# A change to a kernel

A Trainium2 kernel in raw Bass. Each change is traced through the code before it is run; then its result is given, and at the end why.

## The inputs

The reference program's inputs, by name, type and shape:

~~~text
L0_attn_hidden_states: float32 [4, 512, 512]
L0_attn_wq: float32 [512, 512]
L0_attn_bq: float32 [512]
L0_attn_wk: float32 [512, 512]
L0_attn_bk: float32 [512]
L0_attn_wv: float32 [512, 512]
L0_attn_bv: float32 [512]
L0_attn_wl: float32 [512, 512]
L0_attn_bl: float32 [512]
L0_ffn_w1: float32 [1376, 512]
L0_ffn_w2: float32 [1376, 512]
L0_ffn_w3: float32 [512, 1376]
~~~

## The kernel

This version passes the check below. Parts that the changes do not touch are left out, as marked.

~~~python
from contextlib import ExitStack
import numpy as np
import concourse.bass as bass
from concourse import mybir
F32 = mybir.dt.float32
F32R = mybir.dt.float32r
BF16 = mybir.dt.bfloat16
ALU = mybir.AluOpType
ACT = mybir.ActivationFunctionType
AX = mybir.AxisListType
P = 128
NF4 = np.array([-1.0, -0.6961928009986877, -0.5250730514526367, -0.39491748809814453,
                -0.28444138169288635, -0.18477343022823334, -0.09105003625154495, 0.0,
                0.07958029955625534, 0.16093020141124725, 0.24611230194568634,
                0.33791524171829224, 0.44070982933044434, 0.5626170039176941,
                0.7229568362236023, 1.0], dtype=np.float32)
BOUNDS = (NF4[:-1] + NF4[1:]) * np.float32(0.5)
LEVELS = len(BOUNDS)
QBLOCK = 64
EPS = 1e-5
TINY = 1.2e-38
STEEP = float(2.0 ** 64)
def level_bound(i):
    b = BOUNDS[i]
    return float(b if NF4[i + 1] > 0 else np.nextafter(b, np.float32(2.0), dtype=np.float32))
def layer_kernel(nc, x, wq, bq, wk, bk, wv, bv, w1, w2, w3, out):
    B, S, E = x.shape
    T = B * S
    KC = E // P
    H, D = 32, 16
    HID = w1.shape[0]
    NJ = -(-HID // P)
    HLAST = HID - (NJ - 1) * P
    TB = 256
    NB = T // TB
    NT = TB // P
    Q4 = 4
    TI = TB // Q4
    GI = 16
    NG = TI // GI
    Q_TERMS = [0, 0, 0, 1, 1, 2]
    K_TERMS = [0, 1, 2, 0, 1, 0]
    KS = D * len(Q_TERMS)
    JA = 5
    J_OF = [range(JA), range(JA, NJ)]
    BLOCKS_A = JA * P * E // (P * QBLOCK)
    BLOCKS_B = (HID - JA * P) * E // (P * QBLOCK)
    BLOCKS_3 = HID * E // (P * QBLOCK)
    NA, N_B, N3 = (-(-b // NB) for b in (BLOCKS_A, BLOCKS_B, BLOCKS_3))
    NJH = max(len(js) for js in J_OF)
    QN = 2 * NA + N3
    FA, FB = NA * QBLOCK, N_B * QBLOCK
    LATE = 2
    FIRST_B = (5, 4, 6)
    N_CONST = 5
    NY, NYF, NYB = 3, 2, 3
    xf = x.rearrange("b s e -> (b s) e")
    of = out.rearrange("b s e -> (b s) e")
    flat = [w.rearrange("a b -> (a b)") for w in (w1, w2, w3)]
    qk_d = nc.dram_tensor("qk_parts", [2, 3, E, T], BF16, kind="Internal").ap()
    v_d = nc.dram_tensor("v_feature_major", [E, T], F32, kind="Internal").ap()
    xT_d = nc.dram_tensor("x_feature_major", [E, T], F32, kind="Internal").ap()
    ctx_d = nc.dram_tensor("context_feature_major", [E, T], F32, kind="Internal").ap()
    x1_d = nc.dram_tensor("x1_feature_major", [E, T], F32, kind="Internal").ap()
    dq_d = nc.dram_tensor("dequantised", [3, HID * E], F32, kind="Internal").ap()
    def features(t, t0, n=TB):
        return t.rearrange("(c p) t -> p c t", p=P)[:, :, bass.ds(t0, n)]
    with ExitStack() as both, ExitStack() as first:
        def sb(name, shape, dt, stack=first):
            return stack.enter_context(nc.sbuf_tensor(name, shape, dt))
        def sem(name):
            return both.enter_context(nc.semaphore(name))
        def bank(name, n):
            return both.enter_context(nc.psum_tensor(name, [P, n, 512], F32))
        ident = sb("ident", [P, P], F32, both)
        ident_r = sb("ident_r", [P, P], F32R, both)
        unit = sb("unit", [P, QN], F32, both)
        half_neg = sb("half_neg", [P, NT], F32, both)
        bound_b = sb("bound_b", [P, LEVELS], F32, both)
        part = sb("part", [P, T // P, E], F32, both)
        def in_part(lo, hi):
            return part[:, lo:hi].rearrange("p a e -> p (a e)")
        ctx = in_part(0, 4)[0:Q4 * D].rearrange("p (h i) -> p h i", h=H)
        y1 = in_part(4, 6).rearrange("p (c t) -> p c t", c=KC)
        ctxT = in_part(6, 8).rearrange("p (c t) -> p c t", c=KC)
        diag1 = in_part(8, 9)[:, 0:NT * P].rearrange("p (k m) -> p k m", k=NT)
        mean1 = in_part(8, 9)[:, NT * P:NT * P + TB]
        ve1 = in_part(9, 10)[:, 0:NT]
        rstd1 = in_part(9, 10)[:, NT:2 * NT]
        ones = in_part(9, 10)[:, P:2 * P]
        mean_w = in_part(9, 10)[:, 2 * P:3 * P]
        vT = in_part(10, 12).rearrange("p (c t) -> p c t", c=KC)
        x_tok = part[:, 12:14]
        xT = in_part(14, 16).rearrange("p (c t) -> p c t", c=KC)
        first_b = in_part(10, 16)
        fb_w, fb_acc = first_b[:, 0:2 * FB], first_b[:, 2 * FB:4 * FB]
        fb_y = first_b[:, 4 * FB:(4 + 2 * NYF) * FB].rearrange("p (y f) -> p y f", y=NYF)
        w_h = sb("w_h", [P, 3, KC, E], F32R)
        w_l = sb("w_l", [P, 3, KC, E], F32R)
        bias = sb("bias", [P, 3, KC], F32)
        x_h = sb("x_h", [P, KC, TB], F32R)
        x_l = sb("x_l", [P, KC, TB], F32R)
        qk = sb("qk", [P, 2, KC, TB], F32)
        qk_part = sb("qk_part", [P, 2, 3, KC * TB], BF16)
        q_st = sb("q_st", [KS, H, TB], BF16)
        k_st = sb("k_st", [KS, H, TB], BF16)
        v_bd = sb("v_bd", [P, Q4, D, TI], F32)
        prob2 = sb("prob2", [P, 2, TI, H], F32)
        prob, probT = prob2[:, 0], prob2[:, 1]
        smax = sb("smax", [P, TI], F32)
        ssum = sb("ssum", [P, TI], F32)
        srec = sb("srec", [P, TI], F32)
        sq1 = ctxT
        nf_raw = sb("nf_raw", [P, QN * QBLOCK], F32)
        nf_w = sb("nf_w", [P, QN * QBLOCK], F32)
        nf_acc = sb("nf_acc", [P, QN * QBLOCK], F32)
        nf_y = sb("nf_y", [P, NY, QN * QBLOCK], F32)
        nf_max = sb("nf_max", [P, QN], F32)
        nf_den = sb("nf_den", [P, QN], F32)
        nf_rec = sb("nf_rec", [P, QN], F32)
        nf_scale = sb("nf_scale", [P, QN], F32)
        wst = prob2[:].rearrange("p a i h -> p a (i h)").rearrange("p a (m e) -> p a m e", e=E)
        first.close()
        f1_h = sb("f1_h", [P, 2, KC, NJ * P], F32R, both)
        f1_l = sb("f1_l", [P, 2, KC, NJ * P], F32R, both)
        f3_h = sb("f3_h", [P, NJ, E], F32R, both)
        f3_l = sb("f3_l", [P, NJ, E], F32R, both)
        NS = 5
        stg = sb("stg", [P, NS + 1, KC, P], F32, both)
        x1 = sb("x1", [P, KC, TB], F32, both)
        x1_h = sb("x1_h", [P, KC, TB], F32R, both)
        x1_l = sb("x1_l", [P, KC, TB], F32R, both)
        silu = sb("silu", [P, 2, TB], F32, both)
        hid = silu
        hid_h = sb("hid_h", [P, NJH, TB], F32R, both)
        hid_l = sb("hid_l", [P, NJH, TB], F32R, both)
        nb_w = sb("nb_w", [P, 2 * FB], F32, both)
        rest = stg[:].rearrange("p s c k -> p (s c k)")
        nb_y = rest[:, 0:NYB * 2 * FB].rearrange("p (y f) -> p y f", y=NYB)
        nb_acc = rest[:, NYB * 2 * FB:(NYB + 1) * 2 * FB]
        o_tok = rest[:, 0:NT * E].rearrange("p (k e) -> p k e", k=NT)
        nb_max = sb("nb_max", [P, 2 * N_B], F32, both)
        nb_den = sb("nb_den", [P, 2 * N_B], F32, both)
        nb_scale = sb("nb_scale", [P, 2 * N_B], F32, both)
        nb_rec = sb("nb_rec", [P, 2 * N_B], F32, both)
        st6 = sb("st6", [P, 2, 6], F32, both)
        mv = sb("mv", [P, 2, 2], F32, both)
        ve2 = sb("ve2", [P, 2], F32, both)
        rstd2 = sb("rstd2", [P, 2], F32, both)
        nmr2 = sb("nmr2", [P, 2], F32, both)
        ps_t = bank("ps_t", 2)
        ps_a = bank("ps_a", 2)
        ps_s = bank("ps_s", 2)
        ps_c = bank("ps_c", 2)
        s_const = sem("s_const")
        s_identr = sem("s_identr")
        s_bias = sem("s_bias")
        s_wload = [sem(f"s_wload{i}") for i in range(3)]
        s_wtr = sem("s_wtr")
        s_wh = sem("s_wh")
        s_wl = sem("s_wl")
        s_x = sem("s_x")
        s_xtr = sem("s_xtr")
        s_xT = sem("s_xT")
        s_xh = sem("s_xh")
        s_xl = sem("s_xl")
        s_proj = sem("s_proj")
        s_evac = sem("s_evac")
        s_part_h = sem("s_part_h")
        s_part_r = sem("s_part_r")
        s_part_m = sem("s_part_m")
        s_part_l = sem("s_part_l")
        s_st_q = sem("s_st_q")
        s_st_k = sem("s_st_k")
        s_st_v = sem("s_st_v")
        s_st_xT = sem("s_st_xT")
        s_ld_stack = sem("s_ld_stack")
        s_ld_v = sem("s_ld_v")
        s_score = sem("s_score")
        s_smax = sem("s_smax")
        s_ssub = sem("s_ssub")
        s_exp = sem("s_exp")
        s_ssum = sem("s_ssum")
        s_srec = sem("s_srec")
        s_norm = sem("s_norm")
        s_probT = sem("s_probT")
        s_pv = sem("s_pv")
        s_ctx = sem("s_ctx")
        s_st_ctx = sem("s_st_ctx")
        s_ld_ln = sem("s_ld_ln")
        s_y = sem("s_y")
        s_mean = sem("s_mean")
        s_mean_sb = sem("s_mean_sb")
        s_cen = sem("s_cen")
        s_sq = sem("s_sq")
        s_var = sem("s_var")
        s_ve = sem("s_ve")
        s_rstd = sem("s_rstd")
        s_diag = sem("s_diag")
        s_spread = sem("s_spread")
        s_spread_sb = sem("s_spread_sb")
        s_x1 = sem("s_x1")
        s_st_x1 = sem("s_st_x1")
        s_nld = sem("s_nld")
        s_nmax = sem("s_nmax")
        s_nden = sem("s_nden")
        s_nrec = sem("s_nrec")
        s_nscale = sem("s_nscale")
        s_nnorm = sem("s_nnorm")
        s_ny = sem("s_ny")
        s_nacc = sem("s_nacc")
        s_ndq = sem("s_ndq")
        s_nst = sem("s_nst")
        s_bld = sem("s_bld")
        s_bmax = sem("s_bmax")
        s_bden = sem("s_bden")
        s_brec = sem("s_brec")
        s_bnorm = sem("s_bnorm")
        s_bscale = sem("s_bscale")
        s_by = sem("s_by")
        s_bacc = sem("s_bacc")
        s_bdq = sem("s_bdq")
        s_bst = sem("s_bst")
        s_stg = [sem(f"s_stg{i}") for i in range(NS + 1)]
        s_pad = sem("s_pad")
        s_ftr = sem("s_ftr")
        s_fh = sem("s_fh")
        s_fl = sem("s_fl")
        s_x1ld = sem("s_x1ld")
        s_x1h = sem("s_x1h")
        s_x1l = sem("s_x1l")
        s_gu = sem("s_gu")
        s_silu = sem("s_silu")
        s_hid = sem("s_hid")
        s_hh = sem("s_hh")
        s_hl = sem("s_hl")
        s_down = sem("s_down")
        s_part = sem("s_part")
        s_sum = sem("s_sum")
        s_bn = sem("s_bn")
        s_mv = sem("s_mv")
        s_ve2 = sem("s_ve2")
        s_rstd2 = sem("s_rstd2")
        s_nmr2 = sem("s_nmr2")
        s_o = sem("s_o")
        s_out = [sem(f"s_out{k}") for k in range(NT)]
        def wait(eng, s, value):
            if not (isinstance(value, int) and value <= 0):
                eng.wait_ge(s, value)
        def waits(eng, *pairs):
            for s, v in pairs:
                if not isinstance(v, int):
                    eng.compute_val(v)
            for s, v in pairs:
                wait(eng, s, v)
        def hold(eng, s, value):
            eng.wait_ge(s_const, N_CONST)
            wait(eng, s, value)
        def phase_1_over(eng):
            eng.wait_ge(s_st_x1, 16 * NB)
            eng.wait_ge(s_nst, 3 * 16 * NB)
        def attention_over(eng):
            eng.wait_ge(s_pv, NG * NB)
            eng.wait_ge(s_nst, 3 * 16 * NB)
        def first_block(n):
            return isinstance(n, int) and n == 0
        def iterations(eng, body, between=lambda: None):
            body(0, True, False, False)
            body(1, True, True, False)
            with eng.Fori(2, NB) as n:
                body(n, True, True, True)
            body(NB, False, True, True)
            body(NB + 1, False, False, True, between)
        def start_of(n, count, blocks):
            lap = count * NB - blocks
            return 0 if isinstance(n, int) and n == 0 else (n * count - lap) * QBLOCK
        def rows_view(t, lo, hi):
            return t[lo * E:hi * E].rearrange("(p f) -> p f", p=P)
        PARTS = [(rows_view(flat[w], 0, hi), rows_view(dq_d[w], 0, hi), blocks, count, col)
                 for w, hi, blocks, count, col in ((0, JA * P, BLOCKS_A, NA, 0), (1, JA * P, BLOCKS_A, NA, FA),
                                                   (2, HID, BLOCKS_3, N3, 2 * FA))]
        PARTS_B = [(rows_view(flat[w], JA * P, HID), rows_view(dq_d[w], JA * P, HID), w * FB) for w in range(2)]
        def blocks_of(t):
            return t.rearrange("p (b k) -> p b k", k=QBLOCK)
        def slice_buffers(n):
            return (fb_w, fb_acc, fb_y, NYF) if isinstance(n, int) and n == 0 else (nb_w[:], nb_acc, nb_y, NYB)
        def gu(j):
            return (ps_a, ps_s)[(j // 2) % 2][:, j % 2]
# ... lines 289 to 307 left out
        def prep_bank(i):
            return ps_s[:, i % 2] if i % 4 < 2 else ps_a[:, i % 2]
# ... lines 310 to 315 left out
            def token(v):
                if not isinstance(v, int):
                    for size in (1, 2, 4):
                        sp.compute_val(v * size)
                return v
            def places(n):
                at = [start_of(n, count, blocks) for _, _, blocks, count, _ in PARTS]
                for v in at:
                    if not isinstance(v, int):
                        sp.compute_val(v * 4)
                return at
            def load_x(n):
                t0 = token(n * TB)
                wait(sp, s_xtr, n)
                sp.dma_start(x_tok[:], xf[bass.ds(t0, TB), :].rearrange("(k p) e -> p k e", p=P)
                             ).then_inc(s_x, 16)
            def load_slice(n):
                at = places(n)
                wait(sp, s_nnorm, n)
                for w, (src, _, _, count, col) in enumerate(PARTS):
                    sp.dma_start(nf_raw[:, col:col + count * QBLOCK],
                                 src[:, bass.ds(at[w], count * QBLOCK)]).then_inc(s_nld, 16)
# ... lines 338 to 341 left out
                def token(v):
                    if not known:
                        for size in (1, 2, 4):
                            sp.compute_val(v * size)
                    return v
# ... lines 347 to 433 left out
            def known(n):
                return isinstance(n, int)
            def offset(v):
                if not known(v):
                    sp.compute_val(v * 4)
                return v
            def load_x1(half, n):
                t0 = offset(n * TB)
                wait(sp, s_x1l, NB * half + n)
                sp.dma_start(x1[:], features(x1_d, t0)).then_inc(s_x1ld, 16)
            def load_slice_b(n):
                at = offset(start_of(n, N_B, BLOCKS_B))
                if not (known(n) and n == 1):
                    wait(sp, s_by, LEVELS * n)
                for src, _, col in PARTS_B:
                    sp.dma_start(slice_buffers(n)[0][:, col:col + FB], src[:, bass.ds(at, FB)]).then_inc(s_bld, 16)
            def store_slice(n):
                at = offset(start_of(n, N_B, BLOCKS_B))
                wait(sp, s_bdq, n + 1)
                for _, dst, col in PARTS_B:
                    sp.dma_start(dst[:, bass.ds(at, FB)], slice_buffers(n)[1][:, col:col + FB]).then_inc(s_bst, 16)
            def store(n):
                for k in range(NT):
                    t0 = offset(n * TB + k * P)
                    wait(sp, s_o, NT * n + k + 1)
                    sp.dma_start(of[bass.ds(t0, P), :], o_tok[:, k]).then_inc(s_out[k], 16)
            def begin():
                attention_over(sp)
                load_slice_b(0)
                load_x1(0, 0)
                stage(2 * NS)
# ... lines 465 to 518 left out
                def rest(i):
                    v = qk[:, i].rearrange("p c t -> p (c t)")
                    pool.wait_ge(s_part_h, 2 * n + i + 1)
                    pool.tensor_tensor(v, v, qk_part[:, i, 0], ALU.subtract).then_inc(s_part_r, 1)
                def low(i):
                    pool.wait_ge(s_part_m, 2 * n + i + 1)
                    pool.tensor_tensor(qk_part[:, i, 2], qk[:, i].rearrange("p c t -> p (c t)"),
                                       qk_part[:, i, 1], ALU.subtract).then_inc(s_part_l, 1)
# ... lines 527 to 550 left out
            def keep_scale_b(n):
                pool.wait_ge(s_bmax, n + 1)
                wait(pool, s_bdq, n)
                pool.tensor_tensor(nb_scale[:], nb_max[:], unit[:, 0:2 * N_B], ALU.mult).then_inc(s_bscale, 1)
            def dequantise_b(n):
                pool.wait_ge(s_bscale, n + 1)
                pool.wait_ge(s_bacc, LEVELS * (n + 1))
                v = blocks_of(slice_buffers(n)[1])
                pool.tensor_tensor(v, v, nb_scale[:].unsqueeze(2).to_broadcast([P, 2 * N_B, QBLOCK]), ALU.mult
                                   ).then_inc(s_bdq, 1)
            def low(half, n):
                nj = len(J_OF[half])
                done = len(J_OF[0]) * NB * half + nj * n
                for j in range(nj):
                    pool.wait_ge(s_hh, done + j + 1)
                    if j == 0:
                        wait(pool, s_down, NT * (NB * half + n))
                    pool.tensor_tensor(hid_l[:, j], hid[:, j % 2], hid_h[:, j].bitcast(F32), ALU.subtract
                                       ).then_inc(s_hl, 1)
            def split(half, n):
                before = len(J_OF[0]) * NB * half + len(J_OF[half]) * (n + 1)
                pool.wait_ge(s_x1h, NB * half + n + 2)
                wait(pool, s_gu, before)
                pool.tensor_tensor(x1_l[:], x1[:], x1_h[:].bitcast(F32), ALU.subtract).then_inc(s_x1l, 1)
            def rstd(n):
                for k in range(NT):
                    pool.wait_ge(s_ve2, NT * n + k + 1)
                    pool.tensor_tensor(rstd2[:, k:k + 1], ve2[:, k:k + 1], half_neg[:, 0:1], ALU.pow
                                       ).then_inc(s_rstd2, 1)
            def begin():
                keep_scale_b(0)
                split(0, -1)
            iterations(pool, body, begin)
            dequantise_b(0)
            def ffn(half, n, last=False):
                if not half and not last:
                    keep_scale_b(n + 1)
                low(half, n)
                if not (half and last):
                    split(half, n)
                if not half and not last:
                    dequantise_b(n + 1)
                if half:
                    rstd(n)
# ... lines 595 to 603 left out
        def _(act):
            act.wait_ge(s_const, N_CONST + 1 + LEVELS)
            act.activation(ident_r[:], ident[:], ACT.Copy).then_inc(s_identr, 1)
            def cut_x(n):
                wait(act, s_st_xT, 16 * n)
                act.wait_ge(s_xtr, n + 1)
                act.activation(xT[:].rearrange("p c t -> p (c t)"), ps_t[:].rearrange("p a b -> p (a b)"),
                               ACT.Copy).then_inc(s_xT, 1)
                act.wait_ge(s_xT, n + 1)
                wait(act, s_proj, 6 * n)
                act.activation(x_h[:], xT[:], ACT.Copy).then_inc(s_xh, 1)
# ... lines 615 to 621 left out
                def steep(lo, hi, unit):
                    for i in range(lo, hi):
                        if i == 0:
                            act.wait_ge(s_nnorm, unit + 1)
                        at = LEVELS * unit + i
                        wait(act, s_nacc, at - NY + 1)
                        act.activation(nf_y[:, i % NY], nf_w[:], ACT.Identity,
                                       bias=bound_b[:, i:i + 1], scale=STEEP).then_inc(s_ny, 1)
                step = [0]
                def some(k):
                    hi = min(step[0] + k, LEVELS - LATE)
                    steep(step[0], hi, n)
                    step[0] = hi
                def exp(g):
                    if att:
                        act.wait_ge(s_ssub, NG * (n - 1) + g + 1)
                        act.activation(prob[:, g * GI:(g + 1) * GI], prob[:, g * GI:(g + 1) * GI], ACT.Exp,
                                       scale=1.0 / float(np.sqrt(np.float32(D)))).then_inc(s_exp, 1)
# ... lines 640 to 651 left out
                    def middle(i):
                        act.wait_ge(s_part_r, 2 * n + i + 1)
                        act.activation(qk_part[:, i, 1], qk[:, i].rearrange("p c t -> p (c t)"), ACT.Copy
                                       ).then_inc(s_part_m, 1)
# ... lines 656 to 685 left out
                def out_of_psum(ready, copied):
                    if ln:
                        act.wait_ge(ready, n - 1)
                        act.activation(mean1, ps_t[:, 0, 0:TB], ACT.Copy).then_inc(copied, 1)
# ... lines 690 to 711 left out
            def prepare(stages):
                lo = prep_at[0]
                prep_at[0] = hi = min(lo + stages, len(prep))
                for i in range(lo, hi):
                    w, j = prep[i]
                    act.wait_ge(s_ftr, i + 1)
                    src = prep_bank(i)
                    if w < 2:
                        dst, src = f1_h[:, w, :, j * P:(j + 1) * P], src.rearrange("p (c k) -> p c k", c=KC)
                    else:
                        dst = f3_h[:, j]
                    act.activation(dst, src, ACT.Copy).then_inc(s_fh, 1)
            step_b = [0]
            def steep_b(steps, n):
                w, _, y, ring = slice_buffers(n)
                for i in range(step_b[0], min(step_b[0] + steps, LEVELS)):
                    if i == 0:
                        act.wait_ge(s_bnorm, n + 1)
                    wait(act, s_bacc, LEVELS * n + i - ring + 1)
                    act.activation(y[:, i % ring], w, ACT.Identity,
                                   bias=bound_b[:, i:i + 1], scale=STEEP).then_inc(s_by, 1)
                step_b[0] = min(step_b[0] + steps, LEVELS)
            def split(block_n, done):
                act.wait_ge(s_x1ld, 16 * (block_n + 1))
                wait(act, s_gu, done)
                act.activation(x1_h[:], x1[:], ACT.Copy).then_inc(s_x1h, 1)
            def between():
                if prep_at[0] == 0:
                    prepare(3)
                    split(0, 0)
                    prepare(3 * JA - 3)
                    steep_b(FIRST_B[0] + NYF, 0)
                else:
                    steep_b(FIRST_B[1], 0)
            iterations(act, body, between)
            steep_b(LEVELS, 0)
# ... lines 748 to 751 left out
                def some(k):
                    if not half and not last:
                        steep_b(k, n + 1)
                def high(j):
                    act.wait_ge(s_hid, done + j + 1)
                    if j == 0:
                        wait(act, s_down, NT * block_n)
                    act.activation(hid_h[:, j], hid[:, j % 2], ACT.Copy).then_inc(s_hh, 1)
# ... lines 760 to 796 left out
            def turn_x(n):
                pe.wait_ge(s_x, 16 * (n + 1))
                wait(pe, s_xT, n)
                for c in range(KC):
                    for k in range(NT):
                        t = pe.transpose(ps_t[:].rearrange("p a b -> p (a b)")[:, c * TB + k * P:c * TB + k * P + P],
                                         x_tok[:, k, c * P:(c + 1) * P], ident[:])
                t.then_inc(s_xtr, 1)
# ... lines 805 to 817 left out
            def three(dst, wh, wl, rh, rl, start, stop, skip=False):
                pe.matmul(dst, wh, rh, start=start, stop=False, skip_group_check=skip)
                pe.matmul(dst, wh, rl, start=False, stop=False, skip_group_check=skip)
                return pe.matmul(dst, wl, rh, start=False, stop=stop, skip_group_check=skip)
            def body(n, proj, att, ln, between=lambda: None):
                def scores(g):
                    b = n - 1
                    if not att:
                        return
                    wait(pe, s_ssub, NG * b + g - 1)
                    for i in range(GI):
                        for q in range(Q4):
                            s = q * TI + g * GI + i
                            t = pe.matmul(ps_s[32 * q:32 * q + 32, g % 2, i * H:(i + 1) * H],
                                          q_st[:, :, s], k_st[:, :, s], start=True, stop=True)
                    t.then_inc(s_score, 1)
                def project(u):
                    if not proj:
                        return
                    i, half = divmod(u, 2)
                    wait(pe, s_evac, 6 * n + u - 1)
                    for a in range(2):
                        m = 2 * half + a
                        for c in range(KC):
                            t = three(ps_a[:, u % 2, a * TB:a * TB + TB],
                                      w_h[:, i, c, m * P:(m + 1) * P], w_l[:, i, c, m * P:(m + 1) * P],
                                      x_h[:, c], x_l[:, c], c == 0, c == KC - 1)
                    t.then_inc(s_proj, 1)
# ... lines 846 to 935 left out
                def down(k, js):
                    for j in js:
                        if k == 0:
                            pe.wait_ge(s_hh, done + j + 1)
                            pe.wait_ge(s_hl, done + j + 1)
                        tok, chunk = slice(k * P, (k + 1) * P), J_OF[half][j]
                        t = three(ps_c[:, k], hid_h[:, j, tok], hid_l[:, j, tok], f3_h[:, chunk], f3_l[:, chunk],
                                  half == 1 and j == 0, j == nj - 1, skip=not half)
                    return t
# ... lines 945 to 963 left out
        def _(dve):
            def scales(n):
                dve.wait_ge(s_nld, 3 * 16 * (n + 1))
                wait(dve, s_nscale, n)
                dve.tensor_reduce(nf_max[:], blocks_of(nf_raw[:]), AX.X, ALU.max, apply_absolute_value=True
                                  ).then_inc(s_nmax, 1)
                dve.wait_ge(s_nmax, n + 1)
                dve.tensor_scalar(nf_den[:], nf_max[:], TINY, None, ALU.max).then_inc(s_nden, 1)
                dve.wait_ge(s_nden, n + 1)
                wait(dve, s_nnorm, n)
                dve.reciprocal(nf_rec[:], nf_den[:]).then_inc(s_nrec, 1)
# ... lines 975 to 996 left out
                def some(k):
                    if proj:
                        hi = min(step[0] + k, LEVELS - LATE)
                        lift(step[0], hi, n)
                        step[0] = hi
                b = n - 1
                def part_of(t, g):
                    return t[:, g * GI:(g + 1) * GI]
                def wide(t, g):
                    return part_of(t, g).unsqueeze(2).to_broadcast([P, GI, H])
                def biggest(g):
                    dve.wait_ge(s_score, NG * b + g + 1)
                    dve.tensor_reduce(part_of(smax, g), scores_of(g), AX.X, ALU.max).then_inc(s_smax, 1)
                def scores_of(g):
                    return ps_s[:, g % 2].rearrange("p (i t) -> p i t", t=H)
                def shift(g):
                    dve.wait_ge(s_smax, NG * b + g + 1)
                    dve.tensor_tensor(part_of(prob, g), scores_of(g), wide(smax, g), ALU.subtract
                                      ).then_inc(s_ssub, 1)
                def total(g):
                    dve.wait_ge(s_exp, NG * b + g + 1)
                    dve.tensor_reduce(part_of(ssum, g), part_of(prob, g), AX.X, ALU.add).then_inc(s_ssum, 1)
                def invert(g):
                    dve.wait_ge(s_ssum, NG * b + g + 1)
                    dve.reciprocal(part_of(srec, g), part_of(ssum, g)).then_inc(s_srec, 1)
                def normalise(g):
                    dve.wait_ge(s_srec, NG * b + g + 1)
                    dve.tensor_tensor(part_of(prob, g), part_of(prob, g), wide(srec, g), ALU.mult
                                      ).then_inc(s_norm, 1)
                def turn(g):
                    dve.wait_ge(s_norm, NG * b + g + 1)
                    if g == 0:
                        wait(dve, s_pv, NG * b)
                    dve.transpose(part_of(probT, g).rearrange("p i h -> p (i h)"),
                                  part_of(prob, g).rearrange("p i h -> p (i h)")).then_inc(s_probT, 1)
                def softmax():
                    for step, g in ((biggest, 0), (biggest, 1), (shift, 0), (shift, 1),
                                    (total, 0), (biggest, 2), (invert, 0), (shift, 2), (normalise, 0),
                                    (total, 1), (turn, 0), (biggest, 3), (invert, 1), (shift, 3), (normalise, 1), (some, proj),
                                    (total, 2), (turn, 1), (invert, 2), (total, 3), (normalise, 2), (some, proj),
                                    (invert, 3), (turn, 2), (normalise, 3)):
                        step(g)
                    if proj:
                        some(1)
                    turn(3)
# ... lines 1042 to 1086 left out
            def lift_b(steps, n):
# ... lines 1088 to 1099 left out
                step_b[0] = min(step_b[0] + steps, LEVELS)
            turns = iter(FIRST_B)
            def between():
                if prep_at[0] == 0:
                    scales_b(0)
                    prepare(3 * JA)
                lift_b(next(turns), 0)
# ... lines 1107 to 1111 left out
                def some(k):
                    if not half and not last:
                        lift_b(k, n + 1)
# ... lines 1115 to 1157 left out
_INS = ["L0_attn_hidden_states", "L0_attn_wq", "L0_attn_bq", "L0_attn_wk", "L0_attn_bk", "L0_attn_wv",
        "L0_attn_bv", "L0_ffn_w1", "L0_ffn_w2", "L0_ffn_w3"]
def kernel(**inputs):
# ... lines 1161 to 1164 left out
    for name in _INS:
        a = np.ascontiguousarray(inputs[name])
        arrays[f"in_{name}"] = a
        args.append(nc.dram_tensor(f"in_{name}", a.shape, mybir.dt.from_np(a.dtype), kind="ExternalInput").ap())
    shape = inputs["L0_attn_hidden_states"].shape
    args.append(nc.dram_tensor("out_0", shape, F32, kind="ExternalOutput").ap())
# ... lines 1171 to 1174 left out
~~~

## The check

Each version is built for the chip and then run in the instruction-level simulator with its race detector on. The run must end, and the outputs must be finite and agree with the reference within bounds. A version can fail by a data race, a semaphore race, a deadlock, NaN or inf, wrong values, a read of memory that it has not written, or a refusal by the build. The simulator fills memory that was never written with NaN and refuses most reads of bytes that still belong to an earlier tile.

## Change 1, to the kernel above

~~~diff
--- before.py
+++ after.py
@@ -51,7 +51,7 @@
     QN = 2 * NA + N3
     FA, FB = NA * QBLOCK, N_B * QBLOCK
     LATE = 2
-    FIRST_B = (5, 4, 6)
+    FIRST_B = (2, 6, 6)
     N_CONST = 5
     NY, NYF, NYB = 3, 2, 3
     xf = x.rearrange("b s e -> (b s) e")
~~~

### Trace

1. The diff has one hunk: `FIRST_B = (5, 4, 6)` becomes `(2, 6, 6)`.
   - ACT uses it in `steep_b(FIRST_B[0] + NYF, 0)` and `steep_b(FIRST_B[1], 0)`.
   - DVE uses it in `turns = iter(FIRST_B)` and `lift_b(next(turns), 0)`.
   - Touched: the split of slice 0's level steps, the ring `fb_y` of two slots, `s_by` and `s_bacc`. No shape, address, bank or allocation changes.

2. ACT, first turn. NF4 has 16 entries, so LEVELS is 15. The old call asked for 5+2=7 steps; the new one asks for 2+2=4, i=0..3. Each does `wait(act, s_bacc, LEVELS * n + i - ring + 1)`, which with n=0 and ring=2 is i-1. The last, i=3, needs `s_bacc` 2. Can DVE reach 2 in its first turn? `lift_b(next(turns), 0)` now takes 2 levels, i=0 and 1, whose `s_by` increments come from ACT steps that need no more than 0. The turn matches exactly, as the old one did (i=6 needed 5, and DVE did 5).

3. ACT, second turn. Six more steps make i=4..9. The last needs `s_bacc` 8. DVE's second turn takes it from 2 to 8. ACT is two steps ahead through the ring, so DVE's levels 2..7 have their `s_by`. No cross wait is introduced between the two turns: each engine's need is met by the other's same turn.

4. Ring reuse. Step i writes `y[:, i % ring]`. Step 8 overwrites slot 0 after level 6, which needs `s_bacc` 7, and its wait is exactly 8-2+1=7. These waits depend on i and not on where the turns are cut, so the slot order holds for any split. The reader's own lines in `lift_b` are left out.

5. ACT, remainder. `steep_b(LEVELS, 0)` after `iterations` clamps at 15 through `min(step_b[0] + steps, LEVELS)`, so ACT emits all 15 steps whether `between` ran two or three times. Step 14 needs `s_bacc` 13.

6. DVE, remainder. Does DVE also reach 15? The old tuple sums to 5+4+6=15, exactly LEVELS. The new one sums to 2+6+6=14, so consuming the whole iterator leaves `step_b[0]` at 14, and the clamp cannot add a level. ACT's step 14 is still admitted (14 is at least 13), but no printed DVE line lifts level 14 of slice 0. Lines 1107 to 1111, after `between`, are left out, so a closing DVE call like ACT's is not visible. The third entry is not read by any printed ACT line; on DVE it is what completes the old 15.

7. Who needs the fifteenth increment? Pool runs `dequantise_b(0)` after `iterations`, with `pool.wait_ge(s_bacc, LEVELS * (n + 1))`, that is 15. With 14 levels that wait stays unmet unless a later slice raises the semaphore. Until it is met, `s_bdq` is 0.
   - SP's `store_slice(0)` waits `s_bdq` 1.
   - Pool's later `low`, which raises `s_hl`, sits behind this wait in Pool's program.
   - PE's `down` waits `pe.wait_ge(s_hl, done + j + 1)`.
   So the first FFN block stops.

8. Could a lift of slice 1 supply the missing count? `lift_b`'s own waits are left out, as is any reset of `step_b`. Even if slice 1 advanced the counter, every later total would be one short: the last slice's wait is 15*NB against at most 15*NB-1. A borrowed increment moves the stop later and does not remove it.

9. Other places. The preparation schedules `prepare(3)`, `prepare(3 * JA - 3)` and DVE's `prepare(3 * JA)` do not use FIRST_B. `fb_w` is reloaded by no later slice, since `slice_buffers` switches to `nb_w` for n>0; `load_slice_b` therefore gains no hazard. Operands and engines are unchanged, so nothing new is offered to the build's legality checks.

10. Weighing. The changed cuts in steps 2 to 4 keep every producer and consumer matched. The one imbalance is 14 lifts against a wait for 15, fed only by the DVE turns in the printed lines. That gives an unmet semaphore wait on every schedule, with Pool stopped at `dequantise_b(0)` and PE behind it. An unseen closing lift on DVE is the reservation; the old sum being exactly LEVELS speaks against one being needed. The forecast is a hang.

Verdict before the run: it deadlocks (chance of passing: 36 in 100).

### Result

The version deadlocked.

~~~text
DeadlockException: Deadlock detected!
simulate(): machine quiescent with 12 timeline(s) still parked — deadlock:
  Core 0: PL waits for DVE, DVE waits for SP, SP waits for PL.
  The program has branches, so an instruction said to be still to come may never run.
  Core 0: PL is stuck at I-825 (TensorTensor, kernel.py:559): s_bacc (Sem168) is 14 and must be >= 15. DVE I-5189 (TensorScalarPtr, kernel.py:1094) would add 1, but comes 1 instruction after I-5188, where DVE is stuck; 29 more instructions would add to it.
  Core 0: DVE is stuck at I-5188 (EventSemaphore, just before kernel.py:1094): s_bst (Sem170) is 0 and must be >= 32. SP I-526 (DMACopy, kernel.py:454) would add 16, but SP is stuck at it; 5 more instructions would add to it.
  Core 0: SP is stuck at I-526 (DMACopy, kernel.py:454): s_bdq (Sem169) is 0 and must be >= 1. PL I-825 (TensorTensor, kernel.py:559) would add 1, but PL is stuck at it; 2 more instructions would add to it.
  Core 0: PE is stuck at I-3717 (Matmult, kernel.py:819): s_hl (Sem188) is 0 and must be >= 1. PL I-830 (TensorTensor, kernel.py:568) would add 1, but comes 3 instructions after I-825, where PL is stuck; 32 more instructions would add to it.
  Core 0: ACT is stuck at I-1448 (Even
~~~

## Trying a fix

Steps 6 and 7 found this: `(2, 6, 6)` sums to 14, hence `s_bacc` 14 against Pool's 15, `s_bdq` 0 against SP's 1, and `s_bst` 0 against DVE's 32. The repair must supply level 14 of slice 0; a third entry of 7 keeps the moved cuts.

~~~diff
--- before.py
+++ after.py
@@ -52,5 +52,5 @@
     FA, FB = NA * QBLOCK, N_B * QBLOCK
     LATE = 2
-    FIRST_B = (2, 6, 6)
+    FIRST_B = (2, 6, 7)
     N_CONST = 5
     NY, NYF, NYB = 3, 2, 3
~~~

The DVE turns now sum to 2+6+7=15, so Pool's `dequantise_b(0)` gets its count and SP can store slice 0. ACT reads only the first two entries and clamps at 15; its step 14 needs `s_bacc` 13. The risk is a left-out wait around the third turn, which now covers levels 8 to 14 instead of 9 to 14 as in the passing kernel. The run already drove DVE through 14 levels, so this risk is small. Chance of passing: 94 in 100.

The patched version passed the check.

The run confirms that a sum of 15 ends the deadlock, and no second fault showed in the simulator; the patched version was not run on a chip. The patch cures the fault, because level 14 of slice 0 is really lifted. It keeps the change's first two entries, 2 and 6, and gives up only its third. The forecast's risk about a left-out wait in the third turn did not show. The count for `s_bst` in the try comes from the failing run's message; steps 6 and 7 did not name it.

## Why change 1 failed

The entries of `FIRST_B` must sum to at least `LEVELS` on DVE, since `min(step_b[0] + steps, LEVELS)` clamps only an excess and nothing lifts a missing level of slice 0 later. Before the change 5+4+6 gave exactly 15. A chip would hang too, since the waits are real semaphore waits in a cycle; the failing version was not run there.

The trace in hindsight. The forecast was right. Step 6 decided it with the sum of 14, and step 7 found the Pool wait and what stands behind it.

Step 8 left open that slice 1 might lend the missing count and so move the stop later. That did not occur: DVE was held by `s_bst` before its next lift, so no increment could be borrowed.

Steps 6 and 8 rested on left-out lines: whether DVE has a closing lift, and what `lift_b` waits for. The failing run settles both here: no lift of slice 0 remained, and DVE was stuck on `s_bst` before its next lift. The needs of 2, 8 and 13 in steps 2, 3 and 5 hold.

To carry over. When a tuple cuts a fixed count of steps into turns, add its entries for each engine that uses it and compare the sum with the count the consumer waits for; one engine having a closing call that takes the remainder does not mean the other has.
